# A change to a kernel

A Trainium2 kernel in Tile for eight cores. Each change is traced through the code before it is run; then its result is given, and at the end why.

## The inputs

From the reference program:

~~~python
kernel_name = 'mk_xattn_ffn_d1_seqx_r2_6e91ce'
~~~

The reference program's inputs, by name, type and shape, before any split over the cores:

~~~text
x: bfloat16 [8, 512, 1024]
ctx_2048: bfloat16 [8, 512, 1024]
L0_xattn_time_decay: bfloat16 [1024]
L0_xattn_time_first: bfloat16 [1024]
L0_ffn_w_up: bfloat16 [2048, 1024]
L0_ffn_w_down: bfloat16 [1024, 2048]
~~~

## The kernel

This version passes the check below.

~~~python
import numpy as np
from contextlib import ExitStack
from concourse import mybir, bass
from concourse.masks import make_identity
from concourse.libnrt import PhysicalAddress, get_dma_mask_from_physical, logical_to_physical_core_id
AF = mybir.ActivationFunctionType
OP = mybir.AluOpType
AX = mybir.AxisListType
ET = mybir.EngineType
BF, F32, F16 = mybir.dt.bfloat16, mybir.dt.float32, mybir.dt.float16
G = [list(range(8))]
MAGIC = 1536.0
CFG = dict(
    hh="PPPV", num="PPPP", evq1="VVVV", evq2=["VV"] * 4, s1=[2, 2, 2, 2], s2=[3, 3, 3, 3], eps=0.15,
    bn="VVVV", xb="VVVV", y="VVVV", ternA="VVVV", ternC="VPPP", ev="----", ex="----", nh=[2, 1, 1, 1],
    bias=dict(W=100.0, A0=100.0, A1=40.0, A2=20.0, A3=0.0, F0=45.0, F1=25.0, F2=5.0, F3=0.0),
    pri={},
)
def input_shard_spec():
    c = ("core_a", "core_b", "hbm")
    return {
        "x": (c, None, None),
        "ctx_2048": (c, None, None),
        "L0_ffn_w_up": (c, None),
        "L0_ffn_w_down": (None, c),
    }
def hadamard(n):
    h = np.ones((1, 1), np.float32)
    while h.shape[0] < n:
        h = np.block([[h, h], [h, -h]])
    return h
class VT:
    def __init__(self, plan, pool, name):
        self.plan, self.pool, self.name, self.i, self.users, self.acc = plan, pool, name, None, [], []
    def __call__(self):
        return self.plan.slots[self.pool][self.i]
class Op:
    __slots__ = ("n", "eng", "cost", "lat", "fn", "pre", "suc", "vts", "pri", "tail", "start", "fin", "name", "st")
class Plan:
    def __init__(self, cfg):
        self.ops, self.slots, self.nslots, self.cfg, self.stage = [], {}, {}, cfg, "W"
    def vt(self, pool, name):
        return VT(self, pool, name)
    def op(self, eng, cost, fn, r=(), w=(), lat=0.0, name=""):
        o = Op()
        o.n, o.eng, o.cost, o.lat, o.fn, o.pre, o.suc, o.vts, o.name, o.st = len(self.ops), eng, cost, lat, fn, set(), [], [], name, self.stage
        for items, wr in ((r, False), (w, True)):
            for it in items:
                v, lo, hi = it if isinstance(it, tuple) else (it, 0, 1 << 30)
                for (p, pw, plo, phi) in v.acc:
                    if (wr or pw) and plo < hi and lo < phi and p is not o:
                        o.pre.add(p)
                v.acc.append((o, wr, lo, hi))
                if v.pool is not None and v not in o.vts:
                    o.vts.append(v)
                    v.users.append(o)
        self.ops.append(o)
        return o
    def solve(self):
        cfg = self.cfg
        for o in self.ops:
            for p in o.pre:
                p.suc.append(o)
        for o in reversed(self.ops):
            o.tail = o.cost + o.lat + max((s.tail + 0.15 for s in o.suc), default=0.0)
            o.pri = o.tail + cfg["bias"][o.st] + cfg["pri"].get(o.name, 0.0)
        npre = {o: len(o.pre) for o in self.ops}
        est = {o: 0.0 for o in self.ops}
        ready = {o for o in self.ops if not npre[o]}
        free = {}
        slot_t = {p: [0.0] * n for p, n in self.nslots.items()}
        held = {p: [None] * n for p, n in self.nslots.items()}
        left = {}
        out = []
        run, warm = 0.0, False
        while ready:
            cand = []
            for o in ready:
                t = max(est[o], free.get(o.eng, 0.0))
                need = {}
                ok = True
                for v in o.vts:
                    if v.i is None:
                        need[v.pool] = need.get(v.pool, 0) + 1
                for p, k in need.items():
                    av = sorted(slot_t[p][i] for i in range(self.nslots[p]) if held[p][i] is None)
                    if len(av) < k:
                        ok = False
                        break
                    t = max(t, av[k - 1])
                if ok:
                    cand.append((t, o))
            if not cand:
                raise RuntimeError("no step can run: " + ", ".join(sorted(o.name for o in ready)))
            t0 = min(t for t, _ in cand)
            e0 = min((t, -o.pri, o.n, o.eng) for t, o in cand)[3]
            t, o = max(((t, o) for t, o in cand if o.eng == e0 and t <= t0 + cfg["eps"]), key=lambda c: (c[1].pri, -c[1].n))
            for v in o.vts:
                if v.i is None:
                    v.i = min((i for i in range(self.nslots[v.pool]) if held[v.pool][i] is None), key=lambda i: slot_t[v.pool][i])
                    held[v.pool][v.i] = v
                    left[v] = len(v.users)
                    slot_t[v.pool][v.i] = 0.0
            cost = o.cost
            if o.eng == "PE":
                if t - free.get("PE", -9.0) > (1.7 if warm else 1.0):
                    run, warm = t, False
                warm = warm or t - run >= 3.4
                cost *= (1.234 if t > 40 else 1.0) if warm else 2.0
            o.start, o.fin = t, t + cost
            free[o.eng] = o.fin
            for v in o.vts:
                slot_t[v.pool][v.i] = max(slot_t[v.pool][v.i], o.fin + o.lat + 0.2)
                left[v] -= 1
                if not left[v]:
                    held[v.pool][v.i] = None
            ready.discard(o)
            out.append(o)
            for s in o.suc:
                if s.eng == o.eng:
                    lat = 0.0 if s.eng == "PE" else 0.1
                else:
                    lat = 0.22
                est[s] = max(est[s], o.fin + o.lat + lat)
                npre[s] -= 1
                if not npre[s]:
                    ready.add(s)
        assert len(out) == len(self.ops)
        self.order = sorted(out, key=lambda o: (o.start, o.n))
        self.span = max(o.fin + o.lat for o in out)
        return self.span
def kernel(tc, ins, outs):
    build(tc, ins, outs, CFG)
def build(tc, ins, outs, cfg, dry=False):
    P = Plan(cfg)
    op, vt = P.op, P.vt
    nc = tc.nc if not dry else None
    if not dry:
        V, S, Pl, T = nc.vector, nc.scalar, nc.gpsimd, nc.tensor
        out = outs[0]
        x_d, v_d = ins["x"][0], ins["ctx_2048"][0]
        wu_d, wd_d = ins["L0_ffn_w_up"], ins["L0_ffn_w_down"]
        td_d, tf_d = ins["L0_xattn_time_decay"], ins["L0_xattn_time_first"]
    P.nslots = dict(T=4, A=4, S=16, L=9, X=8, Q=2, R=3)
    ctx = ExitStack()
    t_ = {}
    class Fixed:
        def __init__(self, name):
            self.name = name
        def __call__(self):
            return t_[self.name]
    if not dry:
        cp = ctx.enter_context(tc.tile_pool(name="const", bufs=1))
        pp = ctx.enter_context(tc.tile_pool(name="psum", bufs=1, space=bass.MemoryType.PSUM))
        mk = lambda shape, dt, name: cp.tile(shape, dt, name=name)
        P.slots = dict(
            T=[pp.tile([128, 1024], BF, name=f"T{i}") for i in range(4)],
            A=[pp.tile([128, 512], F32, name=f"A{i}") for i in range(4)],
            S=[mk([128, 1024], BF, f"S{i}") for i in range(P.nslots["S"])],
            L=[mk([128, 2048], BF, f"L{i}") for i in range(P.nslots["L"])],
            X=[mk([128, 1040], BF, f"X{i}") for i in range(8)],
            Q=[mk([128, 1024], F16, f"Q{i}") for i in range(2)],
            R=[mk([128, 512], F16, f"R{i}") for i in range(P.nslots["R"])],
        )
    def fixed(name, shape, dt):
        v = VT(P, None, name)
        if not dry:
            t_[name] = mk(shape, dt, name)
        v.__class__ = FV
        return v
    class FV(VT):
        def __call__(self):
            return t_[self.name]
    b3 = lambda ap: ap.rearrange("p (b t) -> p b t", t=128)
    x3 = lambda ap: ap.rearrange("p (b t) -> p b t", t=130)
    P.stage = "W"
    xt = fixed("xt", [128, 4, 1024], BF)
    vtt = fixed("vt", [128, 4, 1024], BF)
    td, tf = fixed("td", [128, 8], BF), fixed("tf", [128, 8], BF)
    h16 = fixed("h16", [128, 128], BF)
    idb, idh = fixed("idb", [128, 128], BF), fixed("idh", [128, 128], F16)
    ones32 = fixed("ones32", [128, 128], F32)
    cst = fixed("cst", [128, 8], F32)
    HB = fixed("HB", [128, 4, 512], BF)
    dec, uu, upos = fixed("dec", [128, 8], F32), fixed("uu", [128, 8], F32), fixed("upos", [128, 8], F32)
    DEC = fixed("DEC", [128, 1040], F32)
    sm, sme = fixed("sm", [128, 4], F32), fixed("sme", [128, 8, 4], F32)
    tot, tot2 = fixed("tot", [128, 4], F32), fixed("tot2", [128, 2], F32)
    ws, winv = fixed("ws", [128, 2], F32), fixed("winv", [128, 2], F32)
    junk = fixed("junk", [128, 2048], BF)
    ev = [[fixed(f"ev{m}{h}", [128, 8, 1024], BF) for h in range(2)] for m in range(2)]
    big = fixed("big", [128, 8, 1024], BF)
    MAG, LNB, EPS, L32, NMG = (lambda: t_["cst"][:, 0:1]), (lambda: t_["cst"][:, 1:2]), (lambda: t_["cst"][:, 2:3]), (lambda: t_["cst"][:, 3:4]), (lambda: t_["cst"][:, 4:5])
    wur, wdr = vt("L", "wur"), vt("L", "wdr")
    dl = {}
    def load(v, cost, fn, name, w=None, r=()):
        dl[name] = op("D", cost, fn, r=r, w=[w or v], lat=2.0, name=name)
    def xload(j, which):
        src = (x_d if which == "x" else v_d).rearrange("(n p) c -> p n c", p=128)
        ins_ = nc.sync.dma_start(out=(xt if which == "x" else vtt)()[:, j, :], in_=src[:, j, :])
        if j >= 2:
            tc.add_manual_dep(ins_.ins, t_["tot_inst"].ins.name, mybir.DependencyInfo(mybir.DependencyClass.Sync, mybir.DependencyReason.DATA), reason="after the sums")
    op("P", 0.1, lambda: S.preload_act_table_set("natural_log_exp_and_others"), name="tab")
    load(wur, 1.56, lambda: nc.sync.dma_start(out=wur()[:].rearrange("p (n c) -> p n c", n=2), in_=wu_d.rearrange("(n p) c -> p n c", p=128)), "wur")
    load(wdr, 1.59, lambda: nc.scalar.dma_start(out=wdr()[:].rearrange("p (n c) -> p n c", n=8), in_=wd_d.rearrange("(n p) c -> p n c", p=128)), "wdr")
    load(None, 0.8, lambda: xload(0, "x"), "x0", w=(xt, 0, 1))
    load(h16, 0.1, lambda: nc.scalar.dma_start(out=h16()[:], in_=nc.inline_tensor(hadamard(128).astype(mybir.dt.np(BF)), name="hadamard128")[:]), "h16")
    def small_load(v, src):
        with nc.allow_non_contiguous_dma(reason="2 KB per-channel vectors"):
            nc.scalar.dma_start(out=v()[:], in_=src.rearrange("(b p) -> p b", p=128))
    load(td, 0.45, lambda: small_load(td, td_d), "td")
    load(tf, 0.45, lambda: small_load(tf, tf_d), "tf")
    load(None, 0.8, lambda: xload(0, "v"), "v0", w=(vtt, 0, 1))
    load(None, 0.8, lambda: xload(1, "x"), "x1", w=(xt, 1, 2))
    load(None, 0.8, lambda: xload(1, "v"), "v1", w=(vtt, 1, 2))
    def consts():
        for i, c in enumerate((MAGIC, 30 * np.log(2.0), 1e-5, -np.log(32.0), -MAGIC)):
            Pl.memset(cst()[:, i:i + 1], float(c))
    op("P", 0.3, consts, w=[cst], name="cst")
    op("P", 0.6, lambda: make_identity(nc, idb()[:]), w=[idb], name="idb")
    op("P", 0.25, lambda: Pl.tensor_copy(idh()[:], idb()[:]), r=[idb], w=[idh], name="idh")
    op("P", 0.15, lambda: Pl.memset(ones32()[:], 1.0), w=[ones32], name="ones")
    def zero_pads():
        for t in P.slots["X"]:
            Pl.memset(x3(t[:])[:, :, 0:2], 0.0)
        for t in P.slots["Q"]:
            Pl.memset(t[:, 0:2], MAGIC)
        Pl.memset(x3(DEC()[:])[:, :, 0:2], 0.0)
    pads = vt(None, "pads")
    pads.__class__ = FV
    op("P", 0.6, zero_pads, w=[pads, (DEC, 0, 1)], name="pads")
    h4 = hadamard(4)
    def mkHB(i):
        for j in range(4):
            Pl.tensor_scalar(HB()[:, i, j * 128:(j + 1) * 128], h16()[:], float(h4[j, i]), 0.0, OP.mult, OP.add)
    P.stage = "A0"
    for i in range(4):
        op("P", 1.05, lambda i=i: mkHB(i), r=[h16], w=[(HB, i, i + 1)], name=f"HB{i}")
    def mkdec():
        S.activation(dec()[:], td()[:], AF.Exp)
        S.activation(dec()[:], dec()[:], AF.Exp, scale=-1.0)
    op("S", 0.45, mkdec, r=[td], w=[dec], name="dec")
    op("V", 0.07, lambda: V.tensor_copy(uu()[:], tf()[:]), r=[tf], w=[uu], name="uu")
    op("V", 0.07, lambda: V.tensor_scalar(upos()[:], uu()[:], 0.0, None, OP.max), r=[uu], w=[upos], name="upos")
    op("P", 1.3, lambda: Pl.tensor_copy(x3(DEC()[:])[:, :, 2:130], dec()[:].unsqueeze(2).to_broadcast([128, 8, 128])), r=[dec], w=[(DEC, 1, 2)], name="DEC")
    P.stage = "W"
    st = {}
    def ents():
        st["wcm"] = tc.collective(replica_groups=G, shared_outs=[sme()[:]] + [e()[:] for m in ev for e in m], sems=5, stream="w")
        st["w"] = st["wcm"].__enter__()
    op("S", 1.85, lambda: S.activation(junk()[:], wur()[:], AF.Abs, accum_out=sm()[:, 0:1]), r=[wur], w=[(sm, 0, 1), junk], name="abs0")
    op("S", 0.95, lambda: S.activation(junk()[:, 0:1024], wdr()[:, 0:1024], AF.Abs, accum_out=sm()[:, 1:2]), r=[wdr], w=[(sm, 1, 2), junk], name="abs1")
    op("V", 1.13, lambda: V.tensor_reduce(sm()[:, 2:3], wdr()[:, 1024:2048], AX.X, OP.add, apply_absolute_value=True), r=[wdr], w=[(sm, 2, 3)], name="abs2")
    def send_s():
        cc = st["w"]
        inc = cc.remote_dma_broadcast_einops(sme()[:], sm()[:], remote_sem=cc.sems[4], repeat="R p f -> S p R f")
        cc.wait_inc(cc.sems[4], inc, acquire=[sme()[:]])
    went = vt(None, "went")
    went.__class__ = FV
    smz = op("P", 0.05, lambda: Pl.memset(sm()[:, 3:4], 0.0), w=[(sm, 3, 4)], name="smz")
    op("P", 0.3, ents, w=[went], name="went")
    op("P", 0.3, send_s, r=[sm, went], w=[sme], lat=2.6, name="send_s")
    def dotot():
        t_["tot_inst"] = V.tensor_reduce(tot()[:], sme()[:].rearrange("p r t -> p t r"), AX.X, OP.add)
    op("V", 0.1, dotot, r=[sme], w=[tot], name="tot")
    for j in (2, 3):
        load(None, 0.8, lambda j=j: xload(j, "x"), f"x{j}", w=(xt, j, j + 1), r=[tot])
        load(None, 0.8, lambda j=j: xload(j, "v"), f"v{j}", w=(vtt, j, j + 1), r=[tot])
    pst = vt("T", "pst")
    op("PE", 0.45, lambda: T.matmul(pst()[:, 0:8].bitcast(F32), ones32()[:], tot()[:], start=True, stop=True), r=[tot, ones32], w=[pst], name="pst")
    def dows():
        k = 1.0 / (2048 * 1024)
        ps = pst()[:, 0:8].bitcast(F32)
        V.tensor_copy(tot2()[:, 0:1], ps[:, 0:1])
        V.tensor_reduce(tot2()[:, 1:2], ps[:, 1:3], AX.X, OP.add)
        V.tensor_scalar(ws()[:], tot2()[:], k, 1e-5, OP.mult, OP.max)
        V.reciprocal(winv()[:], ws()[:])
    op("V", 0.6, dows, r=[pst], w=[ws, winv, tot2], name="ws")
    raws = {}
    for m in range(2):
        for h in range(2):
            pt = raws[m, h] = vt("A", f"wT{m}{h}")
            def tr(m=m, h=h, pt=pt):
                d = pt()[:].bitcast(BF)
                for cb in range(8):
                    if m == 0:
                        src = wur()[:, h * 1024 + cb * 128: h * 1024 + (cb + 1) * 128]
                    else:
                        src = wdr()[:, cb * 256 + h * 128: cb * 256 + (h + 1) * 128]
                    T.transpose(d[:, cb * 128:(cb + 1) * 128], src, idb()[:])
            op("PE", 0.43, tr, r=[(wur, wdr)[m], idb], w=[pt], name=f"wtr{m}{h}")
    for m in range(2):
        for h in range(2):
            pt, q, snd = raws[m, h], vt("S", f"wq{m}{h}"), vt("S", f"snd{m}{h}")
            te, tc_ = cfg["ternA"][m * 2 + h], cfg["ternC"][m * 2 + h]
            def tern(i, pt=pt, q=q, snd=snd, m=m, te=te, tc_=tc_):
                qa, raw = q()[:].bitcast(F16), pt()[:].bitcast(BF)
                if i == 0 and te == "S":
                    S.activation(qa, raw, AF.Identity, scale=winv()[:, m:m + 1], bias=MAG())
                elif i == 0:
                    V.tensor_scalar(qa, raw, winv()[:, m:m + 1], MAGIC, OP.mult, OP.add)
                elif i == 1:
                    V.tensor_scalar(qa, qa, MAGIC + 1, MAGIC - 1, OP.min, OP.max)
                else:
                    (Pl if tc_ == "P" else V).tensor_scalar(snd()[:], qa, 1.0, -MAGIC, OP.mult, OP.add)
            op(te, 1.2 if te == "S" else 0.42, lambda tern=tern: tern(0), r=[pt, winv, cst], w=[q], name=f"ternA{m}{h}")
            op("V", 0.36, lambda tern=tern: tern(1), r=[q], w=[q], name=f"ternB{m}{h}")
            op(tc_, 1.15 if tc_ == "P" else 0.36, lambda tern=tern: tern(2), r=[q], w=[snd], name=f"ternC{m}{h}")
            def send(m=m, h=h, snd=snd):
                cc = st["w"]
                s = cc.sems[m * 2 + h]
                e = ev[m][h]()[:]
                inc = cc.remote_dma_broadcast_einops(e, snd()[:], remote_sem=s, repeat="R p f -> S p R f")
                cc.wait_inc(s, inc, acquire=[e])
                if (m, h) == (1, 1):
                    st["wcm"].__exit__(None, None, None)
            tok = vt(None, f"tk{m}{h}")
            tok.__class__ = FV
            op("P", 0.15, send, r=[snd, went], w=[tok, went], name=f"wsend{m}{h}")
            op("D", 5.85, lambda: None, r=[tok, snd], w=[ev[m][h]], lat=2.2, name=f"wdma{m}{h}")
    P_, M_ = {}, {}
    x1_ = {}
    q1_, z1_ = {}, {}
    def small(name, n=1):
        return fixed(name, [128, n], F32)
    def tr8(dst, src, ident, dt=None):
        def f():
            d = dst()[:]
            if dt is not None:
                d = d.bitcast(dt)
            s = src()
            for b in range(8):
                T.transpose(d[:, b * 128:(b + 1) * 128], s[:, b * 128:(b + 1) * 128], ident()[:])
        return f
    def A(j):
        P.stage = f"A{j}"
        xj, vj = (xt, j, j + 1), (vtt, j, j + 1)
        stt, mv, rs = small(f"st{j}", 12), small(f"mv{j}", 2), small(f"rs{j}")
        if cfg["bn"][j] == "V":
            for h in range(2):
                op("V", 0.6, lambda h=h: V.bn_stats(stt()[:, h * 6:(h + 1) * 6], xt()[:, j, h * 512:(h + 1) * 512]), r=[xj], w=[(stt, h, h + 1)], name=f"bn{j}")
            op("V", 0.15, lambda: V.bn_aggr(mv()[:], stt()[:].rearrange("p (h s) -> p h s", h=2)), r=[stt], w=[mv], name=f"ag{j}")
        else:
            op("S", 1.15, lambda: S.activation(junk()[:, 0:1024], xt()[:, j, :], AF.Copy, scale=-1.0 / 1024, accum_out=stt()[:, 0:1]), r=[xj], w=[(stt, 0, 1)], name=f"bn{j}")
            op("S", 1.2, lambda: S.activation(junk()[:, 0:1024], xt()[:, j, :], AF.Square, bias=stt()[:, 0:1], accum_out=stt()[:, 1:2]), r=[xj, (stt, 0, 1)], w=[(stt, 1, 2)], name=f"bs{j}")
            op("V", 0.08, lambda: V.tensor_scalar(mv()[:, 0:1], stt()[:, 0:1], -1.0, None, OP.mult), r=[(stt, 0, 1)], w=[(mv, 0, 1)], name=f"ag{j}")
            op("V", 0.08, lambda: V.tensor_scalar(mv()[:, 1:2], stt()[:, 1:2], 1.0 / 1024, None, OP.mult), r=[(stt, 1, 2)], w=[(mv, 1, 2)], name=f"ah{j}")
        op("S", 0.2, lambda: S.activation(rs()[:], mv()[:, 1:2], AF.Ln, bias=EPS()), r=[mv, cst], w=[rs], name=f"rsl{j}")
        op("S", 0.2, lambda: S.activation(rs()[:], rs()[:], AF.Exp, scale=-0.5), r=[rs], w=[rs], name=f"rse{j}")
        k = vt("S", f"k{j}")
        op("V", 0.36, lambda: V.tensor_scalar(k()[:].bitcast(F16), xt()[:, j, :], mv()[:, 0:1], rs()[:], OP.subtract, OP.mult), r=[xj, mv, rs], w=[k], name=f"k{j}")
        kT = vt("T", f"kT{j}")
        op("PE", 0.43, tr8(kT, lambda: k()[:].bitcast(F16), idh, F16), r=[k, idh], w=[kT], name=f"kT{j}")
        M, nb1, nb2 = small(f"M{j}", 8), small(f"nb1{j}", 8), small(f"nb2{j}", 8)
        op("V", 1.15, lambda: V.tensor_reduce(M()[:], b3(kT()[:].bitcast(F16)), AX.X, OP.max), r=[kT], w=[M], name=f"M{j}")
        if j:
            Mp = M_[j - 1]
            al = small(f"al{j}", 8)
            op("V", 0.08, lambda: V.tensor_tensor(M()[:], M()[:], Mp()[:], OP.max), r=[M, Mp], w=[M], name=f"Mm{j}")
            op("V", 0.08, lambda: V.tensor_tensor(al()[:], Mp()[:], M()[:], OP.subtract), r=[M, Mp], w=[al], name=f"al{j}")
            op("S", 0.2, lambda: S.activation(al()[:], al()[:], AF.Exp), r=[al], w=[al], name=f"ale{j}")
        M_[j] = M
        op("V", 0.08, lambda: V.scalar_tensor_tensor(nb1()[:], M()[:], -1.0, upos()[:], OP.mult, OP.subtract), r=[M, upos], w=[nb1], name=f"nb1{j}")
        op("V", 0.08, lambda: V.tensor_tensor(nb2()[:], nb1()[:], uu()[:], OP.add), r=[nb1, uu], w=[nb2], name=f"nb2{j}")
        NH = cfg["nh"][j]
        nb = 8 // NH
        E1, E2 = vt("X", f"E1{j}"), vt("S", f"E2{j}")
        EV1, EV2 = vt("X", f"EV1{j}"), vt("S", f"EV2{j}")
        PD, PS = vt("X", f"PD{j}"), vt("X", f"PS{j}")
        ld, rd = vt("L", f"ld{j}"), vt("S", f"rd{j}")
        vT, xT, x1T = vt("T", f"vT{j}"), vt("T", f"xT{j}"), vt("S", f"x1T{j}")
        op("PE", 0.43, tr8(vT, lambda: vtt()[:, j, :], idb), r=[vj, idb], w=[vT], name=f"vT{j}")
        def evac(src, eng, name):
            if eng == "-":
                return src
            dst = vt("S", name)
            if eng == "S":
                op("S", 0.95, lambda: S.copy(dst()[:], src()[:]), r=[src], w=[dst], name=name)
            else:
                op("V", 0.36, lambda: V.tensor_copy(dst()[:], src()[:]), r=[src], w=[dst], name=name)
            return dst
        vT = evac(vT, cfg["ev"][j], f"vTs{j}")
        P_[j] = (PD, PS)
        tt = 1024 // NH
        cv, cp_, ca = 0.08 + tt / 1900.0, 0.1 + tt * 1.95e-3, 0.1 + tt / 1200.0
        for q in range(0, 8, 4):
            def e1(q=q):
                for b in range(q, q + 4):
                    S.activation(x3(E1()[:])[:, b, 2:130], kT()[:, b * 128:(b + 1) * 128].bitcast(F16), AF.Exp, bias=nb1()[:, b:b + 1])
            op("S", 1.0, e1, r=[kT, nb1, pads], w=[(E1, 100 + q, 104 + q)], name=f"E1{j}")
        for q in range(0, 8, 4):
            def e2(q=q):
                for b in range(q, q + 4):
                    S.activation(E2()[:, b * 128:(b + 1) * 128], kT()[:, b * 128:(b + 1) * 128].bitcast(F16), AF.Exp, bias=nb2()[:, b:b + 1])
            op("S", 1.0, e2, r=[kT, nb2], w=[(E2, q, q + 4)], name=f"E2{j}")
        if j:
            PDp, PSp = P_[j - 1]
            op("V", 0.09, lambda: V.tensor_tensor(x3(E1()[:])[:, :, 1], x3(PDp()[:])[:, :, 128], al()[:], OP.mult), r=[PDp, al], w=[(E1, 0, 8)], name=f"cD{j}")
            op("V", 0.09, lambda: V.tensor_tensor(x3(EV1()[:])[:, :, 1], x3(PSp()[:])[:, :, 128], al()[:], OP.mult), r=[PSp, al], w=[(EV1, 0, 8)], name=f"cS{j}")
        else:
            op("V", 0.07, lambda: V.memset(x3(E1()[:])[:, :, 1], 0.0), w=[(E1, 0, 8)], name="cD0")
            op("V", 0.07, lambda: V.memset(x3(EV1()[:])[:, :, 1], 0.0), w=[(EV1, 0, 8)], name="cS0")
        def scan(o, i, lo):
            a, z = lo * 130, (lo + nb) * 130
            V.tensor_tensor_scan(o()[:, a:z - 1], DEC()[:, a + 1:z], i()[:, a + 1:z], 0.0, OP.mult, OP.add)
        for lo in range(0, 8, nb):
            hi = lo + nb
            B, t_s = slice(lo, hi), slice(lo * 128, hi * 128)
            i1, i2 = (E1, 100 + lo, 100 + hi), (EV1, 100 + lo, 100 + hi)
            c1, c2 = (E1, lo, hi), (EV1, lo, hi)
            e2_, v2_ = (E2, lo, hi), (EV2, lo, hi)
            d_, s_ = (PD, lo, hi), (PS, lo, hi)
            op("V", cv, lambda B=B: V.tensor_tensor(x3(EV1()[:])[:, B, 2:130], x3(E1()[:])[:, B, 2:130], b3(vT()[:])[:, B, :], OP.mult), r=[i1, vT, pads], w=[i2], name=f"EV1{j}")
            op("V", 0.1 + tt * 2.1e-3, lambda lo=lo: scan(PD, E1, lo), r=[i1, c1, DEC], w=[d_], name=f"scD{j}")
            op("V", 0.1 + tt * 2.1e-3, lambda lo=lo: scan(PS, EV1, lo), r=[i2, c2, DEC], w=[s_], name=f"scS{j}")
            if j == 0:
                op("V", 0.07, lambda B=B: V.tensor_copy(x3(PD()[:])[:, B, 0], x3(E1()[:])[:, B, 2]), r=[i1], w=[d_], name="fD")
                op("V", 0.07, lambda B=B: V.tensor_copy(x3(PS()[:])[:, B, 0], x3(EV1()[:])[:, B, 2]), r=[i2], w=[s_], name="fS")
            op("V", cv, lambda t_s=t_s: V.tensor_tensor(EV2()[:, t_s], E2()[:, t_s], vT()[:, t_s], OP.mult), r=[e2_, vT], w=[v2_], name=f"EV2{j}")
            op("P", cp_, lambda B=B: Pl.tensor_tensor(b3(E2()[:])[:, B, :], x3(PD()[:])[:, B, 0:128], b3(E2()[:])[:, B, :], OP.add), r=[d_, e2_], w=[e2_], name=f"den{j}")
            ne = cfg["num"][j]
            op(ne, cp_ if ne == "P" else cv, lambda B=B, ne=ne: (Pl if ne == "P" else V).tensor_tensor(b3(EV2()[:])[:, B, :], x3(PS()[:])[:, B, 0:128], b3(EV2()[:])[:, B, :], OP.add), r=[s_, v2_], w=[v2_], name=f"num{j}")
            t2 = slice(lo * 256, hi * 256)
            op("S", ca, lambda t_s=t_s, t2=t2: S.activation(ld()[:, t2].bitcast(F32), E2()[:, t_s], AF.Ln, scale=float(2.0 ** 30)), r=[e2_], w=[(ld, lo, hi)], name=f"ld{j}")
            op("S", ca, lambda t_s=t_s, t2=t2: S.activation(rd()[:, t_s], ld()[:, t2].bitcast(F32), AF.Exp, scale=-1.0, bias=LNB()), r=[(ld, lo, hi), cst], w=[(rd, lo, hi)], name=f"rd{j}")
            ye = cfg["y"][j]
            op(ye, cp_ if ye == "P" else cv, lambda t_s=t_s, ye=ye: (Pl if ye == "P" else V).tensor_tensor(EV2()[:, t_s], EV2()[:, t_s], rd()[:, t_s], OP.mult), r=[v2_, (rd, lo, hi)], w=[v2_], name=f"y{j}")
        op("PE", 0.43, tr8(xT, lambda: xt()[:, j, :], idb), r=[xj, idb] + ([(rd, 8 - nb, 8)] if cfg["ex"][j] == "-" else []), w=[xT], name=f"xT{j}")
        xT = evac(xT, cfg["ex"][j], f"xTs{j}")
        for lo in range(0, 8, nb):
            t_s = slice(lo * 128, (lo + nb) * 128)
            op("V", cv, lambda t_s=t_s: V.tensor_tensor(x1T()[:, t_s], EV2()[:, t_s], xT()[:, t_s], OP.add), r=[(EV2, lo, lo + nb), xT], w=[(x1T, lo, lo + nb)], name=f"x1T{j}")
        x1p, x1 = vt("T", f"x1p{j}"), vt("S", f"x1{j}")
        op("PE", 0.43, tr8(x1p, lambda: x1T()[:], idb), r=[x1T, idb], w=[x1p], name=f"x1p{j}")
        op("S", 0.95, lambda: S.copy(x1()[:], x1p()[:]), r=[x1p], w=[x1], name=f"x1{j}")
        x1_[j] = x1
        xb = vt("S", f"xb{j}")
        xe = cfg["xb"][j]
        XE, xcost = (lambda: Pl if xe == "P" else V), 1.1 if xe == "P" else 0.34
        op(xe, xcost, lambda: XE().tensor_tensor(xb()[:, 0:512], x1T()[:, 0:512], x1T()[:, 512:1024], OP.add), r=[x1T], w=[(xb, 0, 1)], name=f"xb{j}")
        op(xe, xcost, lambda: XE().tensor_tensor(xb()[:, 512:1024], x1T()[:, 0:512], x1T()[:, 512:1024], OP.subtract), r=[x1T], w=[(xb, 1, 2)], name=f"xb{j}")
        am, ss = small(f"am{j}", 2), small(f"ss{j}", 2)
        gs = [vt("A", f"g{j}{h}") for h in range(2)]
        s1 = cfg["s1"][j]
        two = s1 >= 2
        if two:
            xc = vt("S", f"xc{j}")
            q4 = lambda v: v()[:].rearrange("p (a b n) -> p a b n", a=2, b=2)
            op("V", 0.34, lambda: V.tensor_tensor(q4(xc)[:, :, 0, :], q4(xb)[:, :, 0, :], q4(xb)[:, :, 1, :], OP.add), r=[xb], w=[(xc, 0, 1)], name=f"xc{j}")
            op("V", 0.34, lambda: V.tensor_tensor(q4(xc)[:, :, 1, :], q4(xb)[:, :, 0, :], q4(xb)[:, :, 1, :], OP.subtract), r=[xb], w=[(xc, 1, 2)], name=f"xc{j}")
        if s1 == 3:
            xd, xc2 = vt("S", f"xd{j}"), xc
            q8 = lambda v: v()[:].rearrange("p (a b n) -> p a b n", a=4, b=2)
            op("V", 0.34, lambda: V.tensor_tensor(q8(xd)[:, :, 0, :], q8(xc2)[:, :, 0, :], q8(xc2)[:, :, 1, :], OP.add), r=[xc2], w=[(xd, 0, 1)], name=f"xd{j}")
            op("V", 0.34, lambda: V.tensor_tensor(q8(xd)[:, :, 1, :], q8(xc2)[:, :, 0, :], q8(xc2)[:, :, 1, :], OP.subtract), r=[xc2], w=[(xd, 1, 2)], name=f"xd{j}")
            xc = xd
        def gmm(h):
            if s1 == 3:
                for i in range(4):
                    n = h * 4 + i
                    T.matmul(gs[h]()[:, i * 128:(i + 1) * 128], xc()[:, n * 128:(n + 1) * 128], HB()[:, 0, 0:128], start=True, stop=True)
            elif two:
                for g in range(2):
                    for i in range(2):
                        n = h * 4 + g * 2 + i
                        T.matmul(gs[h]()[:, g * 256:(g + 1) * 256], xc()[:, n * 128:(n + 1) * 128], HB()[:, i, 0:256], start=(i == 0), stop=(i == 1))
            else:
                for i in range(4):
                    T.matmul(gs[h]()[:], xb()[:, (h * 4 + i) * 128:(h * 4 + i + 1) * 128], HB()[:, i, :], start=(i == 0), stop=(i == 3))
        for h in range(2):
            lo = 1 - h
            op("PE", (0, 0.86, 0.43, 0.22)[s1], lambda h=h: gmm(h), r=[xc if two else (xb, h, h + 1), HB], w=[gs[h]], name=f"g{j}")
            op("S", 0.6, lambda h=h, lo=lo: S.activation(junk()[:, lo:512], gs[h]()[:, lo:512], AF.Square, accum_out=ss()[:, h:h + 1]), r=[gs[h]], w=[(ss, h, h + 1)], name=f"sq{j}")
            op("V", 0.6, lambda h=h, lo=lo: V.tensor_reduce(am()[:, h:h + 1], gs[h]()[:, lo:512], AX.X, OP.max, apply_absolute_value=True), r=[gs[h]], w=[(am, h, h + 1)], name=f"am{j}")
        amx, var, r2, t1, it, qs, z1, K = (small(f"{n}{j}") for n in ("amx", "var", "r2", "t1", "it", "qs", "z1", "K"))
        op("V", 0.08, lambda: V.tensor_tensor(var()[:], ss()[:, 0:1], ss()[:, 1:2], OP.add), r=[ss], w=[var], name=f"var{j}")
        op("S", 0.2, lambda: S.activation(r2()[:], var()[:], AF.Ln, scale=float(2.0 ** -20), bias=EPS()), r=[var, cst], w=[r2], name=f"r2l{j}")
        op("S", 0.2, lambda: S.activation(r2()[:], r2()[:], AF.Exp, scale=-0.5, bias=L32()), r=[r2, cst], w=[r2], name=f"r2e{j}")
        op("V", 0.08, lambda: V.tensor_tensor(amx()[:], am()[:, 0:1], am()[:, 1:2], OP.max), r=[am], w=[amx], name=f"amx{j}")
        op("V", 0.08, lambda: V.tensor_scalar(t1()[:], amx()[:], r2()[:], 1e-5, OP.mult, OP.max), r=[amx, r2], w=[t1], name=f"t1{j}")
        op("V", 0.08, lambda: V.reciprocal(it()[:], t1()[:]), r=[t1], w=[it], name=f"it{j}")
        op("V", 0.08, lambda: V.tensor_scalar(qs()[:], it()[:], r2()[:], 127.0, OP.mult, OP.mult), r=[it, r2], w=[qs], name=f"qs{j}")
        op("V", 0.08, lambda: V.tensor_scalar(z1()[:], t1()[:], ws()[:, 0:1], 1.0 / 127, OP.mult, OP.mult), r=[t1, ws], w=[z1], name=f"z1{j}")
        op("V", 0.08, lambda: V.scalar_tensor_tensor(K()[:], z1()[:], float(64.0 / np.sqrt(2048.0)), z1()[:], OP.mult, OP.mult), r=[z1], w=[K], name=f"K{j}")
        q16 = vt("Q", f"q16{j}")
        for h in range(2):
            lo = 1 - h
            op("S", 0.62, lambda h=h, lo=lo: S.activation(q16()[:, h * 512 + lo:(h + 1) * 512], gs[h]()[:, lo:512], AF.Identity, scale=qs()[:], bias=MAG()), r=[gs[h], qs, cst, pads], w=[(q16, h, h + 1)], name=f"q16{j}")
        qT, q1 = vt("T", f"qT{j}"), vt("S", f"q1{j}")
        op("PE", 0.43, tr8(qT, lambda: q16()[:], idh, F16), r=[q16, idh], w=[qT], name=f"qT{j}")
        if cfg["evq1"][j] == "V":
            op("V", 0.36, lambda: V.tensor_scalar(q1()[:], qT()[:].bitcast(F16), -MAGIC, None, OP.add), r=[qT], w=[q1], name=f"q1{j}")
        else:
            op("S", 1.0, lambda: S.activation(q1()[:], qT()[:].bitcast(F16), AF.Identity, bias=NMG()), r=[qT, cst], w=[q1], name=f"q1{j}")
        q1_[j], z1_[j] = q1, K
    ov = None if dry else out.rearrange("r (n p) c -> p r n c", p=128)
    def F(j):
        P.stage = f"F{j}"
        q1, K, x1 = q1_[j], z1_[j], x1_[j]
        hh, hA = vt("L", f"hh{j}"), vt("L", f"hA{j}")
        def bf(dst, src, lo, n):
            a, b = slice(lo * 128, (lo + n) * 128), slice((lo + n) * 128, (lo + 2 * n) * 128)
            c = 0.07 + n * 128 / 1920.0
            op("V", c, lambda: V.tensor_tensor(dst()[:, a], src()[:, a], src()[:, b], OP.add), r=[(src, lo, lo + 2 * n)], w=[(dst, lo, lo + n)], name=f"bf{j}")
            op("V", c, lambda: V.tensor_tensor(dst()[:, b], src()[:, a], src()[:, b], OP.subtract), r=[(src, lo, lo + 2 * n)], w=[(dst, lo + n, lo + 2 * n)], name=f"bf{j}")
        s2 = cfg["s2"][j]
        def bf4(dst, src, lo, n=2):
            c = 0.07 + 4 * 128 / 1920.0
            s = lambda v: v()[:, lo * 128:(lo + 8) * 128].rearrange("p (a b t) -> p a b t", a=n, b=2)
            op("V", c, lambda: V.tensor_tensor(s(dst)[:, :, 0, :], s(src)[:, :, 0, :], s(src)[:, :, 1, :], OP.add), r=[(src, lo, lo + 8)], w=[(dst, lo, lo + 8)], name=f"bg{j}")
            op("V", c, lambda: V.tensor_tensor(s(dst)[:, :, 1, :], s(src)[:, :, 0, :], s(src)[:, :, 1, :], OP.subtract), r=[(src, lo, lo + 8)], w=[(dst, lo, lo + 8)], name=f"bg{j}")
        for half in range(2):
            e = ev[0][half]
            for q in range(2):
                acc, r = vt("A", f"up{j}{half}{q}"), vt("R", f"r{j}{half}{q}")
                for f in range(4):
                    def up(f=f, q=q, acc=acc, e=e):
                        for cb in range(8):
                            T.matmul(acc()[:, f * 128:(f + 1) * 128], e()[:, q * 4 + f, cb * 128:(cb + 1) * 128], q1()[:, cb * 128:(cb + 1) * 128], start=(cb == 0), stop=(cb == 7))
                    op("PE", 0.43, up, r=[e, q1], w=[(acc, f, f + 1)], name=f"up{j}")
                op("S", 0.5, lambda acc=acc, r=r: S.activation(r()[:], acc()[:], AF.Relu, scale=0.125), r=[acc], w=[r], name=f"re{j}")
                pos = half * 8 + q * 4
                eng, c = ("P", 1.1) if cfg["hh"][j] == "P" else ("V", 0.34)
                op(eng, c, lambda r=r, pos=pos, eng=eng: (Pl if eng == "P" else V).tensor_tensor(hh()[:, pos * 128:(pos + 4) * 128], r()[:], r()[:], OP.mult), r=[r], w=[(hh, pos, pos + 4)], name=f"hh{j}")
            bf(hA, hh, half * 8, 4)
            if s2 >= 3:
                bf4(hh, hA, half * 8)
            if s2 == 4:
                bf4(hA, hh, half * 8, 4)
        if s2 == 4:
            bf(hh, hA, 0, 8)
            hz = hh
        elif s2 == 3:
            bf(hA, hh, 0, 8)
            hz = hA
        else:
            bf(hh, hA, 0, 8)
            hz = hh
        q2 = vt("L", f"q2{j}")
        tq, itq, qs2, dq = (small(f"{n}{j}") for n in ("tq", "itq", "qs2", "dq"))
        q2T = [vt("S", f"q2T{j}{i}") for i in range(2)]
        for gr in range(4):
            acc = vt("A", f"fw{j}{gr}")
            if s2 == 4:
                def fw(gr=gr, acc=acc):
                    for i in range(4):
                        n = gr * 4 + i
                        T.matmul(acc()[:, i * 128:(i + 1) * 128], hz()[:, n * 128:(n + 1) * 128], HB()[:, 0, 0:128], start=True, stop=True)
                op("PE", 0.22, fw, r=[(hz, gr * 4, gr * 4 + 4), HB], w=[acc], name=f"fw{j}")
            elif s2 == 3:
                def fw(gr=gr, acc=acc):
                    for g in range(2):
                        for i in range(2):
                            T.matmul(acc()[:, g * 256:(g + 1) * 256], hz()[:, (gr * 4 + g * 2 + i) * 128:(gr * 4 + g * 2 + i + 1) * 128], HB()[:, i, 0:256], start=(i == 0), stop=(i == 1))
                op("PE", 0.43, fw, r=[(hz, gr * 4, gr * 4 + 4), HB], w=[acc], name=f"fw{j}")
            else:
                def fw(gr=gr, acc=acc):
                    for i in range(4):
                        T.matmul(acc()[:], hz()[:, (gr * 4 + i) * 128:(gr * 4 + i + 1) * 128], HB()[:, i, :], start=(i == 0), stop=(i == 3))
                op("PE", 0.86, fw, r=[(hz, gr * 4, gr * 4 + 4), HB], w=[acc], name=f"fw{j}")
            if gr == 0:
                op("V", 0.12, lambda acc=acc: V.tensor_scalar(tq()[:], acc()[:, 0:1], K()[:], 1e-5, OP.mult, OP.max), r=[acc, K], w=[tq], name=f"tq{j}")
                op("V", 0.08, lambda: V.reciprocal(itq()[:], tq()[:]), r=[tq], w=[itq], name=f"itq{j}")
                op("V", 0.08, lambda: V.tensor_scalar(qs2()[:], itq()[:], K()[:], 127.0, OP.mult, OP.mult), r=[itq, K], w=[qs2], name=f"qs2{j}")
                op("V", 0.08, lambda: V.tensor_scalar(dq()[:], tq()[:], ws()[:, 1:2], 1.0 / 127, OP.mult, OP.mult), r=[tq, ws], w=[dq], name=f"dq{j}")
            op("S", 0.62, lambda gr=gr, acc=acc: S.activation(q2()[:, gr * 512:(gr + 1) * 512].bitcast(F16), acc()[:], AF.Identity, scale=qs2()[:], bias=MAG()), r=[acc, qs2, cst], w=[(q2, gr, gr + 1)], name=f"q2{j}")
            if gr % 2 == 1:
                h = gr // 2
                pT = vt("T", f"q2p{j}{h}")
                op("PE", 0.43, tr8(pT, lambda h=h: q2()[:, h * 1024:(h + 1) * 1024].bitcast(F16), idh, F16), r=[(q2, 2 * h, 2 * h + 2), idh], w=[pT], name=f"q2p{j}")
                if cfg["evq2"][j][h] == "V":
                    op("V", 0.36, lambda h=h, pT=pT: V.tensor_scalar(q2T[h]()[:], pT()[:].bitcast(F16), -MAGIC, None, OP.add), r=[pT], w=[q2T[h]], name=f"q2T{j}")
                else:
                    op("S", 1.0, lambda h=h, pT=pT: S.activation(q2T[h]()[:], pT()[:].bitcast(F16), AF.Identity, bias=NMG()), r=[pT, cst], w=[q2T[h]], name=f"q2T{j}")
        yo = vt("S", f"yo{j}")
        accs = [vt("A", f"dn{j}{h}") for h in range(2)]
        last = j == 3
        def dn(hf, acc, lo, n):
            for fb in range(hf[1], hf[1] + 4):
                T.matmul(acc()[:, lo % 512:lo % 512 + n], q2T[hf[0]]()[:, fb * 128:(fb + 1) * 128], ev[1][hf[0]]()[:, fb, lo:lo + n], start=(hf == (0, 0) and fb == 0), stop=(hf == (1, 4) and fb == 7))
        for lo, n, acc in ((0, 512, accs[0]), (512, 256, accs[1]), (768, 256, vt("A", "dn3x"))) if last else ((0, 512, accs[0]), (512, 512, accs[1])):
            for hf in ((0, 0), (0, 4), (1, 0), (1, 4)):
                op("PE", 0.86 * n / 512, lambda hf=hf, acc=acc, lo=lo, n=n: dn(hf, acc, lo, n), r=[q2T[hf[0]], ev[1][hf[0]]], w=[acc], name=f"dn{j}")
            op("V", 0.12 + n / 960.0, lambda acc=acc, lo=lo, n=n: V.scalar_tensor_tensor(yo()[:, lo:lo + n], acc()[:, lo % 512:lo % 512 + n], dq()[:], x1()[:, lo:lo + n], OP.mult, OP.add), r=[acc, dq, x1], w=[(yo, lo, lo + n)], name=f"yo{j}")
        def share():
            b = big()[:]
            with tc.collective(replica_groups=G, shared_outs=[b], sems=1, stream="o") as cc:
                inc = cc.remote_dma_broadcast_einops(b, yo()[:], remote_sem=cc.sems[0], repeat="R p f -> S p R f")
                cc.wait_inc(cc.sems[0], inc, acquire=[b])
            nc.sync.dma_start(out=ov[:, :, j, :], in_=b)
        t1, t2 = vt(None, "a"), vt(None, "b")
        if not last:
            op("P", 0.3, share, r=[yo], w=[big, t1], name=f"share{j}")
            op("D", 5.85, lambda: None, r=[yo, t1], w=[big], lat=2.3, name=f"odma{j}")
            op("D", 6.3, lambda: None, r=[big], w=[], lat=2.0, name=f"ost{j}")
        else:
            P.last_yo = yo
            op("D", 2.9, lambda: None, r=[(yo, 0, 512)], w=[], lat=1.5, name="tail0")
            op("D", 1.4, lambda: None, r=[(yo, 512, 768)], w=[], lat=1.5, name="tail1")
            op("D", 1.4, lambda: None, r=[yo], w=[], lat=7.0, name="tail2")
    for j in range(4):
        A(j)
        if j:
            F(j - 1)
    F(3)
    P.solve()
    if dry:
        return P
    with tc.manual_schedule(engines={ET.PE, ET.Activation, ET.DVE, ET.Pool}):
        for o in P.order:
            o.fn()
    yo = P.last_yo()
    parts = ((0, 512), (512, 768), (768, 1024))
    with tc.collective(replica_groups=G, shared_outs=[big()[:]], sems=3, stream="p") as cc:
        for arm in tc.SwitchCoreId([ET.Pool, ET.SP], n=128):
            r = arm.logical % 8
            base = arm.logical - r
            phys = [logical_to_physical_core_id(base + k, arm.node_id_4, trn_type="TRN2") for k in range(8)]
            if r != 0:
                pa = PhysicalAddress.from_phys(phys[0], node_id=arm.node_id_4)
                mask = get_dma_mask_from_physical(arm.pa.phys, phys[0])
                for i, (lo, hi) in enumerate(parts):
                    cc.remote_dma(big()[:, r, lo:hi], yo[:, lo:hi], remote_sem=cc.sems[i], pid=pa.pnc, routing_id=pa.rid, dma_engine_mask=mask)
            else:
                cc.wait_entry_barrier(synchronizes=[big()[:]])
                inc = sum(bin(get_dma_mask_from_physical(phys[k], phys[0])).count("1") for k in range(1, 8))
                for i, (lo, hi) in enumerate(parts):
                    cc.wait_inc(cc.sems[i], inc, acquire=[big()[:, 1:8, lo:hi]])
                    nc.sync.dma_start(out=ov[:, 0, 3, lo:hi], in_=yo[:, lo:hi])
                    nc.sync.dma_start(out=ov[:, 1:8, 3, lo:hi], in_=big()[:, 1:8, lo:hi])
    ctx.close()
~~~

## The check

Each version is built for the chip and then run in the instruction-level simulator with its race detector on. The run must end, and the outputs must be finite and agree with the reference within bounds. A version can fail by a data race, a semaphore race, a deadlock, NaN or inf, wrong values, a read of memory that it has not written, or a refusal by the build. The simulator fills memory that was never written with NaN and refuses most reads of bytes that still belong to an earlier tile. Tile gives a tile its slot at its first write; tiles of one tag take their slots in the order in which the code first writes them, while other ready work may be reordered; a deadlock over slots is found when the kernel is built.

## Change 1, to the kernel above

~~~diff
--- before.py
+++ after.py
@@ -11,10 +11,48 @@
 G = [list(range(8))]
 MAGIC = 1536.0
 CFG = dict(
-    hh="PPPV", num="PPPP", evq1="VVVV", evq2=["VV"] * 4, s1=[2, 2, 2, 2], s2=[3, 3, 3, 3], eps=0.15,
-    bn="VVVV", xb="VVVV", y="VVVV", ternA="VVVV", ternC="VPPP", ev="----", ex="----", nh=[2, 1, 1, 1],
-    bias=dict(W=100.0, A0=100.0, A1=40.0, A2=20.0, A3=0.0, F0=45.0, F1=25.0, F2=5.0, F3=0.0),
-    pri={},
+    hh='VPPP',
+    num='PPVV',
+    evq1='VVSV',
+    evq2=['VV', 'SV', 'VS', 'VS'],
+    s1=[2, 2, 3, 3],
+    s2=[3, 3, 3, 4],
+    eps=0.15,
+    bn='VVVV',
+    xb='PVPP',
+    y='PVPV',
+    ternA='VVSS',
+    ternC='PPPV',
+    ev='----',
+    ex='--V-',
+    nh=[2, 1, 1, 1],
+    bias={'W': 100.0, 'A0': 100.0, 'A1': 40.0, 'A2': 20.0, 'A3': 0.0, 'F0': 45.0, 'F1': 25.0, 'F2': 5.0, 'F3': 0.0},
+    pri=[
+        -185.1, -346.9, -298.4, 177, 230.8, -299.9, -215.1, -476.7, -38.2, -361.6, -369.6, -405.7, 420, -284.3, 68.2, 536.5, -40.1, -272, 217.5, -19.1, -374.5, 50.8, 177.9, 307.8,
+        38.3, 316.7, -209.8, -263.1, -528.6, 51.5, -359.4, -122.4, -881.5, 115, -94.1, 161.2, -257.7, 123.9, -433.8, 141.7, 21.4, 98.7, -490, 150.5, -581, -101.8, -136.3, -41.8,
+        -280.4, -96.3, 361.7, -281.8, -159.6, 295.2, -631.8, -162.9, -583.2, 275.6, 545.1, -299.9, 450.8, 489.2, 322.2, 558.7, 610.8, 381.4, -176.9, 346.6, 318.3, 204.6, 18.1, 651.7,
+        326.2, 10.2, 99.5, 883.7, 83.3, 583, -327.3, 391.2, 175.3, 274.5, 400.6, -45.9, 276.7, -506.4, 795.4, -1.5, 371.2, 362.1, 331.8, -162.2, 336, 102.8, 57, 165.2,
+        -155.3, 613.7, 67.3, -21.5, 290.9, 299.4, 543.7, 118.4, 398.9, 547.3, -44.6, 471.6, -298, 312.8, 730.8, 218.3, 673.3, -132.5, 219.6, -337.4, -188.8, 711.6, -50.6, 525,
+        -159.5, 368.9, 680.2, 361.4, 432.8, 735, -345.4, 216.5, 464.3, 449.1, -78.5, 639, 356.3, 432, 305.2, -18.3, 131.9, 600.2, 487.3, -90.9, -430.6, -22.3, 4, 333.9,
+        -412.8, 137.6, 242.2, 181.8, 351.6, -435.4, 47.8, 457.3, 297.2, 149.6, 170.4, -176.5, -120.7, -79.5, 437.7, 35.2, -26.2, 340.4, 232.1, 490, -43.2, -3.2, -527.5, -511.4,
+        476.1, -972.2, 301, 59, 267.7, -46.6, -75.4, -122.2, -5.3, -110.1, 335.4, -136.9, 384.7, -374.6, 481.5, 562.9, 575, 824, 479.4, -9.2, -91.8, 802.2, 181.9, 739.4,
+        947.3, 284, 224.1, -532, 136.1, -125, -16.6, 137.2, 503.5, 371.7, 144.4, 207.1, 473.6, 502.9, 164.3, 247.2, 834.4, 128, -132.7, 27.7, 94, 278.8, 487.6, 731,
+        92.4, 256.4, 875.6, 212.6, 211.5, 568.8, -516.8, 245, -49.8, 510.8, 414.8, 420.5, -337.3, 41.3, 206.1, 203.3, 270.4, 258.1, 129, 512.1, 129.3, 133, 75.4, 455.7,
+        74, 149.4, -11.9, 232.3, 318.1, 6.5, 198.8, 354.8, -114, 663, 457.1, -60.3, 693.2, -514.3, 335.9, -301.6, -4.9, 528.7, 250, 127, 313.7, -113.4, 8.1, 140.7,
+        374.2, -65, 145.8, 75.2, -241.6, 400.4, 459.7, 440.4, 98.2, -165, -322.2, -105.4, 223.2, 352.1, -272.4, 298.4, 193.1, 42.2, 381.6, 60.5, 101.1, 74, 232.9, 481.4,
+        191.7, 777.4, 688.4, 152.1, 115.3, -150.9, 634.8, 349.7, -46.7, 527.4, 0.1, -24, -97.4, 450.3, 596.5, 196, -534.7, 684.4, 96.6, 690.6, 67.9, -73, -117.2, 188,
+        211.7, 234.8, 121.1, 330.3, 48.8, 29, 200.3, 74, -265.8, 447, 410.1, 119.6, 259.2, 98.1, 174.4, 480.1, -139.5, -173.3, 354.2, 371.8, 126.8, -27.2, 383.8, 420.9,
+        -186.7, 279, -167.2, 236.4, -46.4, 82, -45.4, -700.3, 203.3, 221.7, 482.3, 156.3, -238.4, -22.2, -219.1, 390.2, 373.8, 217.5, -215.2, -220.7, 168, -78.9, 92.2, 378.8,
+        -438.4, 642, -93, 33.6, 245, 569.7, -106.8, -358.1, 279.7, -132.7, -306.6, -78.7, 418.9, 45.5, 265.4, -244.4, -42.8, -4.9, -8.4, 142.9, -31.8, 319.4, 362.2, 27.8,
+        -291.4, 179.1, 193.1, 270.8, 57.1, -334.6, -550.7, 190.3, 452.4, 520.4, 37.3, -71.7, 101.4, 85.5, -386.7, -13.2, 385.1, -102.9, 185.9, -129.6, 341.4, -41.5, -63.7, -338.6,
+        -297.8, -58, -92.5, 102.5, 55.1, 6.4, -304.5, -57.8, 215.3, -176.5, 77.4, 187.8, -154.6, 105.9, 7.6, 24.3, 767.6, -197.3, 97.1, -139.7, -25.5, 243.4, -207.2, 354.7,
+        73.5, 324.1, 159.6, 710.5, -422.3, 3.3, -165.9, -566, -50.8, 457, 86.7, -22, 361.8, -0, -126, 434.4, -7.3, 72.5, 52.2, -92.4, 7.8, 388.8, -203, 205.6,
+        -359.2, -548.6, -529.2, -32.9, 194.6, 348.4, 144.7, 437.1, 453.8, 85.9, 275.7, 6, 172.5, 32.7, 314, -93.4, -176.9, -435.8, 319.6, 97.6, 442.5, 181.1, 141.6, 784.1,
+        254.7, 213.2, 168.6, 74.6, 90.1, 184.3, 491.5, -168.8, -223.2, 941.2, 362.2, 442.9, 123.4, 93, 567.3, 680.5, 518.5, 604.2, 727.3, -306.4, 215.7, 435.8, 961.2, 34.5,
+        629.6, 491.1, 885.2, 336.4, 625.9, 557.9, 147.6, 238.9, 756.1, 500.4, 823.7, 614.2, 563.2, -375.5, 624.7, 681, 140.3, 722.5, 625.6, -144.6, 337.3, 142.6, 395, 640.1,
+        725.8, 362.8, 274.8, -115.2, 551.9, 398, -3.6, 141.8, 488.2, 256.5, 595.6, 290, 970.1, 121.1, 593.9, 296.8, 557.2, 615, 266.6, 352, 202.2, 324.4, 563.7, 589.4,
+        606.8, 117.9, 401.1, 559.5, 615.1, 249.6, 272.5, 111, 381.9,
+    ],
 )
 def input_shard_spec():
     c = ("core_a", "core_b", "hbm")
@@ -63,7 +101,7 @@
                 p.suc.append(o)
         for o in reversed(self.ops):
             o.tail = o.cost + o.lat + max((s.tail + 0.15 for s in o.suc), default=0.0)
-            o.pri = o.tail + cfg["bias"][o.st] + cfg["pri"].get(o.name, 0.0)
+            o.pri = cfg["pri"][o.n] if cfg["pri"] else o.tail + cfg["bias"][o.st]
         npre = {o: len(o.pre) for o in self.ops}
         est = {o: 0.0 for o in self.ops}
         ready = {o for o in self.ops if not npre[o]}
@@ -448,28 +486,29 @@
             q4 = lambda v: v()[:].rearrange("p (a b n) -> p a b n", a=2, b=2)
             op("V", 0.34, lambda: V.tensor_tensor(q4(xc)[:, :, 0, :], q4(xb)[:, :, 0, :], q4(xb)[:, :, 1, :], OP.add), r=[xb], w=[(xc, 0, 1)], name=f"xc{j}")
             op("V", 0.34, lambda: V.tensor_tensor(q4(xc)[:, :, 1, :], q4(xb)[:, :, 0, :], q4(xb)[:, :, 1, :], OP.subtract), r=[xb], w=[(xc, 1, 2)], name=f"xc{j}")
+        xin = (None, xb, xc if two else None, None)[s1]
         if s1 == 3:
             xd, xc2 = vt("S", f"xd{j}"), xc
+            xin = xd
             q8 = lambda v: v()[:].rearrange("p (a b n) -> p a b n", a=4, b=2)
             op("V", 0.34, lambda: V.tensor_tensor(q8(xd)[:, :, 0, :], q8(xc2)[:, :, 0, :], q8(xc2)[:, :, 1, :], OP.add), r=[xc2], w=[(xd, 0, 1)], name=f"xd{j}")
             op("V", 0.34, lambda: V.tensor_tensor(q8(xd)[:, :, 1, :], q8(xc2)[:, :, 0, :], q8(xc2)[:, :, 1, :], OP.subtract), r=[xc2], w=[(xd, 1, 2)], name=f"xd{j}")
-            xc = xd
         def gmm(h):
             if s1 == 3:
                 for i in range(4):
                     n = h * 4 + i
-                    T.matmul(gs[h]()[:, i * 128:(i + 1) * 128], xc()[:, n * 128:(n + 1) * 128], HB()[:, 0, 0:128], start=True, stop=True)
+                    T.matmul(gs[h]()[:, i * 128:(i + 1) * 128], xin()[:, n * 128:(n + 1) * 128], HB()[:, 0, 0:128], start=True, stop=True)
             elif two:
                 for g in range(2):
                     for i in range(2):
                         n = h * 4 + g * 2 + i
-                        T.matmul(gs[h]()[:, g * 256:(g + 1) * 256], xc()[:, n * 128:(n + 1) * 128], HB()[:, i, 0:256], start=(i == 0), stop=(i == 1))
+                        T.matmul(gs[h]()[:, g * 256:(g + 1) * 256], xin()[:, n * 128:(n + 1) * 128], HB()[:, i, 0:256], start=(i == 0), stop=(i == 1))
             else:
                 for i in range(4):
                     T.matmul(gs[h]()[:], xb()[:, (h * 4 + i) * 128:(h * 4 + i + 1) * 128], HB()[:, i, :], start=(i == 0), stop=(i == 3))
         for h in range(2):
             lo = 1 - h
-            op("PE", (0, 0.86, 0.43, 0.22)[s1], lambda h=h: gmm(h), r=[xc if two else (xb, h, h + 1), HB], w=[gs[h]], name=f"g{j}")
+            op("PE", (0, 0.86, 0.43, 0.22)[s1], lambda h=h: gmm(h), r=[xin if two else (xb, h, h + 1), HB], w=[gs[h]], name=f"g{j}")
             op("S", 0.6, lambda h=h, lo=lo: S.activation(junk()[:, lo:512], gs[h]()[:, lo:512], AF.Square, accum_out=ss()[:, h:h + 1]), r=[gs[h]], w=[(ss, h, h + 1)], name=f"sq{j}")
             op("V", 0.6, lambda h=h, lo=lo: V.tensor_reduce(am()[:, h:h + 1], gs[h]()[:, lo:512], AX.X, OP.max, apply_absolute_value=True), r=[gs[h]], w=[(am, h, h + 1)], name=f"am{j}")
         amx, var, r2, t1, it, qs, z1, K = (small(f"{n}{j}") for n in ("amx", "var", "r2", "t1", "it", "qs", "z1", "K"))
@@ -603,6 +642,8 @@
         if j:
             F(j - 1)
     F(3)
+    if dry == "graph":
+        return P
     P.solve()
     if dry:
         return P
~~~

### Trace

1. The hunks in order.
 - CFG: changes engine choices in `hh`, `num`, `evq1`, `evq2`, `xb`, `y`, `ternA`, `ternC`; sets `ex='--V-'`, `s1=[2,2,3,3]`, `s2=[3,3,3,4]`; replaces the dict `pri` with a list.
 - `solve`: priority becomes `cfg["pri"][o.n]`.
 - `A(j)`: new name `xin`, and `xc = xd` removed. Touches the S slots and the A banks.
 - End of `build`: an early return for `dry == "graph"`.

2. Is the list as long as the op list? It has 23 rows of 24 and a last row of 9, so 561 entries. The ops before A(0): 10 (table and loads), 5 constants, 4 HB, 4 (`dec` to `DEC`), 3 abs, 4 (`smz` to `tot`), 4 loads, 2 (`pst`, `ws`), 4 `wtr`, 20 for ternary and sends. That is 60. A(0) with nh=2 gives 67, A(1) 56, A(2) 59 (one evacuation, two `xd`), A(3) 58: 240. F(0) to F(2) give 63 each. F(3) has four more butterfly ops, 12 `dn`, 3 `yo` and 3 tails: 72. The sum is 60+240+189+72 = 561. The last index is 560, so nothing runs off the list.

3. Can arbitrary priorities break an order? A step enters `ready` only when `npre` is zero, and its start is at least the predecessor's `fin`. The emission order `(start, n)` therefore keeps every recorded edge. A slot is reused only after `held` is None and `t` reaches `slot_t`. The four `wsend` ops all write `went`, so (1,1), which exits the context, stays last. `share0..2` all write `big`, so they stay in order. `xload(2)` reads `tot`, so `t_["tot_inst"]` exists when it is called.

4. Which steps rely on order without an edge? `cD0` and `cS0` write column 1 of X slots without reading `pads`, and `zero_pads` writes columns 0:2. Both write 0.0, so either order leaves zero. For j ≥ 1 `cD` reads PD of j-1, which descends from `pads`. `q16` names `pads`, so column 0 of Q holds MAGIC. `tab` is entry 0 at -185.1, on "P". Of the Pool steps ready at zero, `pads` has 68.2, `smz` -209.8, `went` -263.1, so `tab` lands near the start, before any loaded input. A later place would only move or add table loads.

5. Does the `xin` edit give the right operands? The `xc` lambdas look the name up when called. With the removed line, s1=3 would have made them write xd; now `xc` keeps its first value. s1=2: the tuple picks `xc`, and `gmm` reads `xin` = xc, as before. s1=3: `xin = xd`. `xb` adds at block distance 4, `xc` (n=256) at distance 2, `xd` (a=4, b=2, n=128) at distance 1. That is all three levels of the eight blocks, so `HB[:,0,0:128]`, built with `h4[0,0]=1`, is the plain 128 Hadamard. Matmul i=0 writes columns 0:128 of the bank, i=3 writes 384:512. Each has start=True. The Trainium skill's PSUM page says the flag clears bits for the whole bank but not data; nothing accumulates across these, so all 512 columns stand. The op reads `xin` and HB, so both halves of `xd` come first.

6. s2=4 for j=3. Half 0: `bf(hA, hh, 0, 4)` distance 4, `bf4(hh, hA, 0)` distance 2, `bf4(hA, hh, 0, 4)` with t=128 distance 1. Half 1 does the same at 8..15. Then `bf(hh, hA, 0, 8)` distance 8, `hz = hh`. Four levels for 16 blocks, source and destination never the same tile. Is hh overwritten while `bf` still reads it? `bf4` writes (hh, 0, 8), which conflicts with the earlier reads, so the edge exists. `fw` gr=0 writes n=0 at columns 0:128. Column 0 is the sum of the nonnegative squares, so `tq` still takes the maximum. gr=3 uses n=12..15, inside 16.

7. `ex[2]='V'`. `tr8(xT, ...)` receives the PSUM object as an argument, then `xT` is rebound to the S object. Does a late lookup matter? The `x1T` lambda should see the rebound one, and its read list names it as well. The copy writes all 1024 columns first. The dropped read of `rd` is a timing edge; xT needs only xt and idb.

8. Engines. The Pool steps added: `hh` (R to L), `xb`, `y`, `ternC`; all SBUF operands. `num` moves from Pool to V for j=2 and 3. No Pool operand is in PSUM. Same-engine reads on Pool stay on the same partitions. `ternA` on S for m=1 reads PSUM bf16, scale `winv[:,1:2]`, bias MAG, and writes fp16 into SBUF; near 1536 fp16 steps by 1, so rounding to an integer holds. The ScalarE page gives one fused multiply-add, which may move only near ties against V. `evq1[2]` and some `evq2` read PSUM fp16 and add `NMG`, column 4 of cst; cst is in their reads. Values within ±127 are exact in bf16. `te` and `tc_` are bound as defaults.

9. Space and slots. S stays at 16 tiles; `xd` for j=2,3 and `xTs2` draw on it. No new SBUF allocation. Could `solve` find no candidate? It would raise at build. Following 561 priorities through slot counts is beyond a hand run; the demand grows by at most a few S entries, while T and A demand does not rise. In fact `xTs2` may hold T earlier than before, since its `rd` edge is gone, but its copy needs only an S slot and frees T. This stays a residual chance.

10. Sync queue. `xload(3)` may be traced among other loads, but by the recorded edges each waits only on `tot`. The output stores of `share` wait on data that no later SP load blocks on all cores in a cycle. The `"graph"` return is not taken with `dry=False`.

11. Weighing. The riskiest new access is the read of `xd` by `gmm` for j=2,3. It is closed by `xin = xd` and the read list `xin if two`. The list length fits exactly, and the levels of both transforms are complete. What remains is a stuck slot search under the new priorities, possible but not shown. The forecast is that the version runs and agrees with the reference.

Verdict before the run: it passes the check (chance of passing: 88 in 100).

### Result

The version passed the check.

## Why change 1 passed

A near version produced NaN or inf:

~~~text
concourse.bass_interp.WorkerFailure: Worker process crashed during simulation: 1 (exit code 1), 2 (exit code 1), 3 (exit code 1), 4 (exit code 1), 5 (exit code 1), 6 (exit code 1), 7 (exit code 1), 8 (exit code 1)
Worker 1 raised bass_rust.NonfiniteError: dt.float32@A2_106_set:[[512, 128], [1, 512]]_acted has 63560 nonfinite elements, 96.98486328125%
(The other workers' errors are in this exception's `raised`, and on stderr.)
~~~

From that version to this one:

~~~diff
--- before.py
+++ after.py
@@ -487,20 +487,21 @@
             op("V", 0.34, lambda: V.tensor_tensor(q4(xc)[:, :, 0, :], q4(xb)[:, :, 0, :], q4(xb)[:, :, 1, :], OP.add), r=[xb], w=[(xc, 0, 1)], name=f"xc{j}")
             op("V", 0.34, lambda: V.tensor_tensor(q4(xc)[:, :, 1, :], q4(xb)[:, :, 0, :], q4(xb)[:, :, 1, :], OP.subtract), r=[xb], w=[(xc, 1, 2)], name=f"xc{j}")
+        xin = (None, xb, xc if two else None, None)[s1]
         if s1 == 3:
             xd, xc2 = vt("S", f"xd{j}"), xc
+            xin = xd
             q8 = lambda v: v()[:].rearrange("p (a b n) -> p a b n", a=4, b=2)
             op("V", 0.34, lambda: V.tensor_tensor(q8(xd)[:, :, 0, :], q8(xc2)[:, :, 0, :], q8(xc2)[:, :, 1, :], OP.add), r=[xc2], w=[(xd, 0, 1)], name=f"xd{j}")
             op("V", 0.34, lambda: V.tensor_tensor(q8(xd)[:, :, 1, :], q8(xc2)[:, :, 0, :], q8(xc2)[:, :, 1, :], OP.subtract), r=[xc2], w=[(xd, 1, 2)], name=f"xd{j}")
-            xc = xd
         def gmm(h):
             if s1 == 3:
                 for i in range(4):
                     n = h * 4 + i
-                    T.matmul(gs[h]()[:, i * 128:(i + 1) * 128], xc()[:, n * 128:(n + 1) * 128], HB()[:, 0, 0:128], start=True, stop=True)
+                    T.matmul(gs[h]()[:, i * 128:(i + 1) * 128], xin()[:, n * 128:(n + 1) * 128], HB()[:, 0, 0:128], start=True, stop=True)
             elif two:
                 for g in range(2):
                     for i in range(2):
                         n = h * 4 + g * 2 + i
-                        T.matmul(gs[h]()[:, g * 256:(g + 1) * 256], xc()[:, n * 128:(n + 1) * 128], HB()[:, i, 0:256], start=(i == 0), stop=(i == 1))
+                        T.matmul(gs[h]()[:, g * 256:(g + 1) * 256], xin()[:, n * 128:(n + 1) * 128], HB()[:, i, 0:256], start=(i == 0), stop=(i == 1))
             else:
                 for i in range(4):
@@ -508,5 +509,5 @@
         for h in range(2):
             lo = 1 - h
-            op("PE", (0, 0.86, 0.43, 0.22)[s1], lambda h=h: gmm(h), r=[xc if two else (xb, h, h + 1), HB], w=[gs[h]], name=f"g{j}")
+            op("PE", (0, 0.86, 0.43, 0.22)[s1], lambda h=h: gmm(h), r=[xin if two else (xb, h, h + 1), HB], w=[gs[h]], name=f"g{j}")
             op("S", 0.6, lambda h=h, lo=lo: S.activation(junk()[:, lo:512], gs[h]()[:, lo:512], AF.Square, accum_out=ss()[:, h:h + 1]), r=[gs[h]], w=[(ss, h, h + 1)], name=f"sq{j}")
             op("V", 0.6, lambda h=h, lo=lo: V.tensor_reduce(am()[:, h:h + 1], gs[h]()[:, lo:512], AX.X, OP.max, apply_absolute_value=True), r=[gs[h]], w=[(am, h, h + 1)], name=f"am{j}")
~~~

The place most easily broken is the late lookup of `xc`. The two `xc{j}` steps are lambdas that call `q4(xc)` only when `o.fn()` runs, long after `A(j)` has returned. They see whatever `xc` is bound to last. In the near version the branch `s1 == 3` ended with `xc = xd`. Both `xc` lambdas then wrote into xd's slot, while the dependency list, fixed at once, still said `w=[(xc, 0, 1)]`. The `xd` lambdas read `q8(xc2)`, the real xc slot, which those steps never filled. The solver had also reserved that slot for a step that never wrote it.

`s1=[2, 2, 3, 3]` first enters this branch at j=2. With the rebinding, xd is built from a slot without this chunk's xc, and `gmm` multiplies it into the A bank. The near run reported 63560 of 65536 nonfinite elements in an activation on `A2`. That name is the third PSUM tile of the A slots, not chunk 2, and the message does not say which step held it. A `g` product built from the wrong slot fits. The message does not fit a slot that was never written at all, because that would be reported as a read of memory that it has not written. What that slot held, leftover values of an earlier user or something else, is not shown.

The passing version removes `xc = xd` and gives the matmul operand its own name, `xin = xd`. The write lambdas keep xc, and `r=[xin if two else ...]` waits for both xd halves. The deciding rule, late binding of closure names, is plain Python seen in the code.

On a chip. No chip run of this version is shown, and a pass in the simulator leaves that open.

The trace in hindsight. The forecast was right. Step 5 decided it: with the removed line, s1=3 "would have made them write xd". Step 2's count holds: 23 rows of 24 plus 9 is 561, equal to 60+240+189+72.

Step 10's "each waits only on `tot`" holds, as far as the recorded edges go, for the loads of chunks 2 and 3: the instruction named in `tc.add_manual_dep` is `t_["tot_inst"]`, the reduction that writes `tot`, so it is the same predecessor. Step 9 slips in "`xTs2` may hold T earlier": `xTs2` is an S tile, and it is the transpose output `xT2` that holds the T slot until the copy has read it.

Step 10's remark on a cycle of stores and step 9's slot search rested on a guess. The pass settles that the solver found a full order and that the build and simulator met no deadlock.

To carry over. When a kernel's steps are deferred lambdas, check each name that is rebound after a lambda is made against the dependency list recorded at that moment, above all in a branch that a configuration change enters for the first time.
